# A change to a kernel

A Trainium2 kernel in raw Bass. Each change is traced through the code before it is run; then its result is given, and at the end why.

## The inputs

The reference program's inputs, by name, type and shape:

~~~text
x: float32 [32, 112, 256]
ctx_512: float32 [32, 375, 128]
g_xattn: float32 [1]
g_ffn: float32 [1]
L0_xattn_Wq: float32 [256, 1024]
L0_xattn_Wk: float32 [128, 1024]
L0_xattn_Wv: float32 [128, 1024]
L0_xattn_Wo: float32 [1024, 256]
L0_xattn_bo: float32 [256]
L0_ffn_router_w: float32 [256, 14]
L0_ffn_rms_w: float32 [14, 256]
L0_ffn_w1: float32 [14, 256, 512]
L0_ffn_w2: float32 [14, 512, 256]
L0_ffn_rms_w_s: float32 [2, 256]
L0_ffn_w1_s: float32 [2, 256, 512]
L0_ffn_w2_s: float32 [2, 512, 256]
~~~

## The kernel

This version passes the check below. Parts that the changes do not touch are left out, as marked.

~~~python
from contextlib import ExitStack
import numpy as np
import concourse.bass as bass
from concourse import mybir
ALU = mybir.AluOpType
ACT = mybir.ActivationFunctionType
F32 = mybir.dt.float32
F32R = mybir.dt.float32r
I32 = mybir.dt.int32
U32 = mybir.dt.uint32
AX = mybir.AxisListType.X
P = 128
B, N, D = 32, 112, 256
M, C = 375, 128
MC, MP = 3, 125
MW = M + 1
H, HD = 16, 64
PAIRS = B // 2
HW_ROW = D + 1
E, HID, TOPK, SHARED = 14, 512, 2, 2
TOK = B * N
# ... lines 22 to 24 left out
def need(eng, sem, value):
    if isinstance(value, int) and value <= 0:
        return
    eng.wait_ge(sem, value)
def apart(eng):
    eng.nop(nofuse=True)
def fuse_weights(nc, io, sb, banks):
    with ExitStack() as ctx:
        def buf(name, shape, dt=F32):
            return ctx.enter_context(nc.sbuf_tensor(name, shape, dt))
        def sem(name):
            return ctx.enter_context(nc.semaphore(name))
# ... lines 37 to 39 left out
        wo = buf("wo", [P, 8, D])
# ... lines 41 to 43 left out
        gates = buf("gates", [P, 2])
        loaded, gate_in = sem("fuse_loaded"), sem("gate_in")
        ident_ok, zeroed = sem("ident_ok"), sem("ident_zeroed")
# ... lines 47 to 53 stand in the diff
        def _(sp):
            sp.dma_start(wk[:], io["Wk"]).then_inc(loaded, 16)
            sp.dma_start(wq[:], io["Wq"].rearrange("(k p) n -> p k n", p=P)).then_inc(loaded, 16)
            sp.dma_start(wv[:], io["Wv"]).then_inc(loaded, 16)
            sp.dma_start(wo[:], io["Wo"].rearrange("(c p) n -> p c n", p=P)).then_inc(loaded, 16)
            sp.dma_start(gates[:, 0:1], io["g_xattn"].partition_broadcast(P)).then_inc(gate_in, 16)
            sp.dma_start(gates[:, 1:2], io["g_ffn"].partition_broadcast(P)).then_inc(gate_in, 16)
            sp.dma_start(sb["bo"][:], io["bo"].partition_broadcast(N)).then_inc(bias_in, 16)
        @block.gpsimd
        def _(pool):
            nc.gpsimd.memset(sb["ident"][:], 0.0).then_inc(zeroed, 1)
# ... lines 65 to 70 stand in the diff
            pool.wait_ge(bias_in, 16)
            pool.wait_ge(tanh_ok, 1)
            nc.gpsimd.tensor_scalar(sb["bo"][:], sb["bo"][:], sb["tanh_g"][0:N, 0:1], None, ALU.mult).then_inc(bias_ok, 1)
            pool.wait_ge(bias_ok, 1)
            pool.wait_ge(pad_ok, 4)
        def turn_sources():
            for i in range(2):
                yield wkT[:, 4 * i:4 * i + 4, :], [wk[:, c * P:(c + 1) * P] for c in range(4 * i, 4 * i + 4)]
            for i in range(2):
                yield wvT[:, 4 * i:4 * i + 4, :], [wv[:, c * P:(c + 1) * P] for c in range(4 * i, 4 * i + 4)]
# ... lines 81 to 84 left out
        def _(pe):
# ... lines 86 to 89 left out
                    last = nc.tensor.transpose(banks[i][:, j * P:(j + 1) * P], src, sb["ident"][:])
# ... lines 91 to 112 left out
        def _(act):
            act.wait_ge(gate_in, 32)
            nc.scalar.activation(sb["tanh_g"][:], gates[:], ACT.Tanh).then_inc(tanh_ok, 1)
            act.wait_ge(tanh_ok, 1)
            for i in range(16):
                act.wait_ge(fused, i + 1)
                scale = HD ** -0.5 if i < 8 else sb["tanh_g"][:, 0:1]
                nc.scalar.activation(fused_part("hi", i), fused_bank(i), ACT.Copy, scale=scale).then_inc(fused_hi, 1)
        @block.vector
        def _(dve):
            for i, (dst, _) in enumerate(turn_sources()):
                dve.wait_ge(turned, i + 1)
                nc.vector.tensor_copy(dst, banks[i][:, :]).then_inc(turned_out, 1)
            dve.wait_ge(tanh_ok, 1)
            for i in range(16):
                dve.wait_ge(fused_hi, i + 1)
                scale = HD ** -0.5 if i < 8 else sb["tanh_g"][:, 0:1]
                nc.vector.scalar_tensor_tensor(out=fused_part("lo", i), in0=fused_bank(i), scalar=scale,
                                               in1=fused_part("hi", i).bitcast(F32), op0=ALU.mult,
                                               op1=ALU.subtract).then_inc(fused_lo, 1)
def attend(nc, io, sb, banks):
    with ExitStack() as ctx:
        def buf(name, shape, dt=F32):
            return ctx.enter_context(nc.sbuf_tensor(name, shape, dt))
        def sem(name):
            return ctx.enter_context(nc.semaphore(name))
# ... lines 139 to 148 left out
        pT = {q: buf("pT_" + q, [MP, 2, MC, 4 * N], F32R) for q in ("hi", "lo")}
        zT = {q: buf("zT_" + q, [P, 2, 4 * N], F32R) for q in ("hi", "lo")}
# ... lines 151 to 155 left out
        rs = buf("rs", [N, 4, 2])
        stats2 = buf("stats2", [N, 6])
        mv2 = buf("mv2", [N, 2])
# ... lines 159 to 165 stand in the diff
        h_stored = [sem(f"h_stored{b}") for b in range(2)]
        res_ready, kv_hi_ready, kv_lo_ready = sem("res_ready"), sem("kv_hi_ready"), sem("kv_lo_ready")
        side_done, side_hi, side_lo = sem("side_done"), sem("side_hi"), sem("side_lo")
# ... lines 169 to 179 left out
        Z, O, SIDE = banks[5], banks[6], banks[7]
        ident = sb["ident"]
        JOBS = [(3, "q", 4), (7, "q", 5), (9, "q", 6), (11, "q", 7), (13, "kv", 1), (16, "xT", 0), (19, "q", 0),
# ... lines 183 to 207 left out
        block = ctx.enter_context(nc.Block())
# ... lines 209 to 214 left out
        def _(sp):
# ... lines 216 to 220 left out
            def load_kv(p, b):
# ... lines 222 to 227 left out
                src = io["ctx"][bass.ds(bi, 1)].rearrange("b (p c) d -> p (b c d)", c=MC)
                sp.dma_start(kv_in[:, b, :], src).then_inc(kv_landed[b], 16)
            def load_res(p, b):
# ... lines 231 to 233 left out
                src = io["x"][bass.ds(bi, 1)].rearrange("b n d -> n (b d)")
                sp.dma_start(x_res[:, b, :], src).then_inc(res_landed[b], 16)
            def store(bi, b):
                sp.wait_ge(h_ready, 2 * bi + 2)
                apart(sp)
                sp.dma_start(io["x2_rows"][bass.ds(bi * N, N)], x2[:, b, :]).then_inc(x_stored[b], 16)
                sp.dma_start(io["h_rows"][bass.ds(bi * N, N)], hrow[:, b, :]).then_inc(h_stored[b], 16)
            load_x(0)
            load_kv(0, 0)
# ... lines 243 to 248 stand in the diff
                    load_x(p + 1)
                    load_kv(p + 1, 0)
                    load_kv(p + 1, 1)
                if not first:
                    load_res(p, 1)
                    store(2 * p - 1, 1)
                if not last:
                    load_res(p + 1, 0)
# ... lines 257 to 262 stand in the diff
        @block.gpsimd
        def _(pool):
            def split_context(p, b):
# ... lines 266 to 268 left out
                apart(pool)
                nc.gpsimd.tensor_copy(kv["hi"][:, b, :], kv_in[:, b, :]).then_inc(kv_hi_ready, 1)
                pool.wait_ge(kv_hi_ready, bi + 1)
                nc.gpsimd.tensor_tensor(kv["lo"][:, b, :], kv_in[:, b, :], kv["hi"][:, b, :].bitcast(F32),
                                        ALU.subtract).then_inc(kv_lo_ready, 1)
            def add_bias(p, b):
                pool.wait_ge(res_landed[b], 16 * p + 16)
                nc.gpsimd.tensor_tensor(x_res[:, b, :], x_res[:, b, :], sb["bo"][:], ALU.add).then_inc(res_ready, 1)
            def newton(r, sem, base):
                nc.gpsimd.tensor_tensor(r[:, 1, :], r[:, 2, :], r[:, 2, :], ALU.mult).then_inc(sem, 1)
                pool.wait_ge(sem, base + 1)
                nc.gpsimd.tensor_tensor(r[:, 1, :], r[:, 1, :], r[:, 0, :], ALU.mult).then_inc(sem, 1)
                pool.wait_ge(sem, base + 2)
                apart(pool)
                nc.gpsimd.tensor_scalar(r[:, 1, :], r[:, 1, :], -0.5, 1.5, ALU.mult, ALU.add).then_inc(sem, 1)
# ... lines 284 to 302 left out
            def body(p, jobs):
                first = isinstance(p, int) and p == 0
                split_context(p, 0)
                add_bias(p, 0)
                if XT in jobs:
                    ln_root(p + 1)
                split_context(p, 1)
                if not first:
                    ln2_root(2 * p - 1)
                add_bias(p, 1)
                ln2_root(2 * p)
# ... lines 314 to 316 left out
        def _(pe):
# ... lines 318 to 321 left out
            def side(p, k):
                _, kind, u = JOBS[k]
                bank = SIDE
# ... lines 325 to 392 left out
            def body(p, jobs):
# ... lines 394 to 416 left out
        def _(act):
            def side(p, k):
                _, kind, u = JOBS[k]
                bank = SIDE
# ... lines 421 to 461 left out
            def body(p, jobs):
# ... lines 463 to 490 left out
        def _(dve):
            def low(dst, src, hi):
                return nc.vector.tensor_tensor(dst, src, hi.bitcast(F32), ALU.subtract)
            def side(p, k):
                _, kind, u = JOBS[k]
                bank = SIDE
# ... lines 497 to 517 left out
            def turned(p, s):
                dve.wait_ge(pT_hi, steps(p, s) + 1)
                at = (s // 4) % 2, slice(None), slice((s % 4) * N, (s % 4 + 1) * N)
# ... lines 521 to 565 left out
            def body(p, jobs):
# ... lines 567 to 607 left out
SHARED_BUFS = [("ident", [P, P], F32), ("tanh_g", [P, 2], F32), ("bo", [N, D], F32),
               ("kvT_hi", [P, 2, MW], F32R), ("kvT_lo", [P, 2, MW], F32R),
               ("wqk_hi", [P, H, 2 * C], F32R), ("wqk_lo", [P, H, 2 * C], F32R),
# ... lines 611 to 616 stand in the diff
            return ctx.enter_context(nc.sbuf_tensor(name, shape, dt))
        def sem(name):
            return ctx.enter_context(nc.semaphore(name))
        h_in = buf("h_in", [P, 2, 4, HW_ROW])
        rw = buf("rw", [P, 2, E])
        rwp = {q: buf("rw_" + q, [P, 2, E], F32R) for q in ("hi", "lo")}
        hT = {q: sb["hT_" + q] for q in ("hi", "lo")}
        logitT = buf("logitT", [E, 2, 4 * P])
        logit = buf("logit", [P, TILES, E])
# ... lines 626 to 633 left out
        pick = [sb[f"pick{k}"] for k in range(TOPK)]
        weight = [sb[f"weight{k}"] for k in range(TOPK)]
        h_landed = [sem(f"rows_landed{b}") for b in range(2)]
# ... lines 637 to 639 left out
        code_made, step, exp_done = sem("code_made"), sem("route_step"), sem("gate_exp_done")
# ... lines 641 to 647 left out
        block = ctx.enter_context(nc.Block())
        @block.sync
        def _(sp):
            sp.dma_start(rw[:], io["router_w"].rearrange("(k p) e -> p k e", p=P)).then_inc(rw_landed, 16)
            rows = io["h_rows"].rearrange("(g t p) d -> p g t d", p=P, t=4)
            def body(g, b, i=None):
                if i is not None or g > 1:
                    sp.wait_ge(l_ready, g - 1)
                    apart(sp)
                sp.dma_start(h_in[:, b, :, :], rows[:, bass.ds(g, 1), :, :].rearrange("p g t d -> p (g t) d")
                             ).then_inc(h_landed[b], 16)
            loop_over_groups(sp, body)
        @block.gpsimd
        def _(pool):
            nc.gpsimd.iota(code_i[:], pattern=[[-1, E]], base=E, channel_multiplier=0).then_inc(code_made, 1)
# ... lines 663 to 665 left out
        def _(pe):
# ... lines 667 to 675 left out
            def logits(g, b):
                pe.wait_ge(hT_lo_ready, 2 * g + 2)
                at = bass.ds(4 * P * g, 4 * P)
# ... lines 679 to 689 left out
            def body(g, b, i=None):
                turn(g, b, i)
                if i is not None or g > 0:
                    logits(g - 1, 1 - b)
# ... lines 694 to 696 left out
        def _(act):
            def body(g, b, i=None):
                for k in range(2):
                    act.wait_ge(turned, 2 * g + k + 1)
                    nc.scalar.copy(hT["hi"][:, k, bass.ds(4 * P * g, 4 * P)], banks[2 * b + k][:, :]).then_inc(hT_hi_ready, 1)
            nc.scalar.preload_act_table_set("natural_log_exp_and_others")
            loop_over_groups(act, body)
            act.wait_ge(step, 2)
            nc.scalar.activation(prob[:], logit[:], ACT.Exp).then_inc(exp_done, 1)
        @block.vector
        def _(dve):
# ... lines 708 to 719 left out
            nc.vector.tensor_copy(rwp["hi"][:], rw[:]).then_inc(rw_hi_ready, 1)
            dve.wait_ge(rw_hi_ready, 1)
            nc.vector.tensor_tensor(rwp["lo"][:], rw[:], rwp["hi"][:].bitcast(F32), ALU.subtract).then_inc(rw_lo_ready, 1)
            def body(g, b, i=None):
                for k in range(2):
                    at = bass.ds(4 * P * g, 4 * P)
                    dve.wait_ge(hT_hi_ready, 2 * g + k + 1)
                    nc.vector.tensor_tensor(hT["lo"][:, k, at], banks[2 * b + k][:, :], hT["hi"][:, k, at].bitcast(F32),
                                            ALU.subtract).then_inc(hT_lo_ready, 1)
                if i is not None or g > 0:
                    logits(g - 1, 1 - b)
            loop_over_groups(dve, body)
            logits(GROUPS - 1, 0)
            def wide(t):
                return t[:].unsqueeze(2).to_broadcast([P, TILES, E])
# ... lines 735 to 748 left out
            for k in range(TOPK):
                dve.wait_ge(step, n)
                nc.vector.tensor_reduce(top[k][:], prob[:], AX, ALU.max).then_inc(step, 1)
                dve.wait_ge(step, n + 1)
                nc.vector.tensor_tensor(tie[:], prob[:], wide(top[k]), ALU.is_equal).then_inc(step, 1)
                dve.wait_ge(step, n + 2)
                nc.vector.tensor_tensor(tie[:], tie[:], codes, ALU.mult).then_inc(step, 1)
                dve.wait_ge(step, n + 3)
                nc.vector.tensor_reduce(first_code[:], tie[:], AX, ALU.max).then_inc(step, 1)
                dve.wait_ge(step, n + 4)
                nc.vector.tensor_tensor(pick[k][:], codes, wide(first_code), ALU.is_equal).then_inc(step, 1)
                n += 5
                if k == 0:
                    dve.wait_ge(step, n)
                    nc.vector.scalar_tensor_tensor(out=prob[:], in0=pick[0][:], scalar=-2.0, in1=prob[:], op0=ALU.mult,
                                                   op1=ALU.add).then_inc(step, 1)
                    n += 1
            dve.wait_ge(step, n)
            nc.vector.scalar_tensor_tensor(out=rowsum[:], in0=top[0][:], scalar=TOP_EPS, in1=top[1][:], op0=ALU.add,
                                           op1=ALU.add).then_inc(step, 1)
            dve.wait_ge(step, n + 1)
            nc.vector.reciprocal(rowsum[:], rowsum[:]).then_inc(step, 1)
            dve.wait_ge(step, n + 2)
            for k in range(TOPK):
# ... lines 773 to 809 stand in the diff
            with eng.Fori(1, GROUPS) as g:
                body(g)
        block = ctx.enter_context(nc.Block())
# ... lines 813 to 828 stand in the diff
            def hidden(g, e):
                item = 2 * g + e
                for j in range(4):
                    if not (isinstance(g, int) and item == 0):
                        pe.wait_ge(silu_done, 4 * (item - 1) + j + 1)
                    for n, (k, (w, h)) in enumerate((k, q) for k in range(2) for q in products):
                        last = nc.tensor.matmul(H_BANK[j][:, :], w1[w][:, e, k, j * P:(j + 1) * P],
                                                hT[h][:, k, bass.ds(4 * P * g, 4 * P)], start=n == 0, stop=n == 5)
                    last.then_inc(h_done, 1)
            def output(item, e):
                pe.wait_ge(hid_lo, 4 * item + 4)
                if not (isinstance(item, int) and item < 2):
                    pe.wait_ge(acc_done, 4 * (item - 2) + 4)
                for t in range(4):
# ... lines 843 to 846 left out
                    if t % 2:
                        last.then_inc(o_done, 1)
            pe.wait_ge(w_lo, 6)
            def body(g):
                hidden(g, 0)
                if not (isinstance(g, int) and g == 0):
                    output(2 * g - 1, 1)
                hidden(g, 1)
                output(2 * g, 0)
            loop_over_groups(pe, body)
            output(2 * GROUPS - 1, 1)
        def weight_parts():
# ... lines 859 to 865 stand in the diff
            for n, (e, dst, src, scale) in enumerate(weight_parts()):
                act.wait_ge(w_landed, 32 * e + 32)
                nc.scalar.activation(dst["hi"], src, ACT.Copy, scale=scale).then_inc(w_hi, 1)
            def body(g):
                for e in range(2):
                    item = 2 * g + e
                    for j in range(4):
                        act.wait_ge(h_done, 4 * item + j + 1)
                        if not (isinstance(g, int) and 4 * item + j < 2):
                            act.wait_ge(hid_lo, 4 * item + j - 1)
                        nc.scalar.activation(hs[:, j % 2, :], H_BANK[j][:, :], ACT.Silu).then_inc(silu_done, 1)
                        act.wait_ge(silu_done, 4 * item + j + 1)
                        if not (isinstance(g, int) and g == 0):
                            act.wait_ge(o_done, 2 * item - 2)
                        nc.scalar.copy(hid["hi"][:, e, j, :], hs[:, j % 2, :]).then_inc(hid_hi, 1)
            loop_over_groups(act, body)
        @block.vector
        def _(dve):
            for n, (e, dst, src, scale) in enumerate(weight_parts()):
                dve.wait_ge(w_hi, n + 1)
                nc.vector.scalar_tensor_tensor(out=dst["lo"], in0=src, scalar=scale, in1=dst["hi"].bitcast(F32),
                                               op0=ALU.mult, op1=ALU.subtract).then_inc(w_lo, 1)
            def accumulate(item, g, e):
                for t in range(4):
                    dve.wait_ge(o_done, 2 * item + t // 2 + 1)
                    if e:
# ... lines 892 to 904 stand in the diff
                    if not (isinstance(g, int) and g == 0):
                        accumulate(item - 2, g - 1, e)
                    for j in range(4):
                        dve.wait_ge(hid_hi, 4 * item + j + 1)
                        nc.vector.tensor_tensor(hid["lo"][:, e, j, :], hs[:, j % 2, :],
                                                hid["hi"][:, e, j, :].bitcast(F32), ALU.subtract).then_inc(hid_lo, 1)
            loop_over_groups(dve, body)
# ... lines 912 to 932 stand in the diff
        sb = {n: keep(n, s, dt) for n, s, dt in KEPT}
        banks = [ctx.enter_context(nc.psum_tensor(f"bank{i}", [P, 512], F32)) for i in range(8)]
        with ExitStack() as ctx2:
            for n, s, dt in SHARED_BUFS:
                if n not in sb:
                    sb[n] = ctx2.enter_context(nc.sbuf_tensor("attend_" + n, s, dt))
            fuse_weights(nc, io, sb, banks)
            attend(nc, io, sb, banks)
# ... lines 941 to 958 stand in the diff
         ("rms_w_s", "L0_ffn_rms_w_s"), ("w1_s", "L0_ffn_w1_s"), ("w2_s", "L0_ffn_w2_s")]
def kernel(**inputs):
# ... lines 961 to 963 left out
    arrays, io = {}, {}
    for short, name in NAMES:
# ... lines 966 to 972 stand in the diff
~~~

## The check

Each version is built for the chip and then run in the instruction-level simulator with its race detector on. The run must end, and the outputs must be finite and agree with the reference within bounds. A version can fail by a data race, a semaphore race, a deadlock, NaN or inf, wrong values, a read of memory that it has not written, or a refusal by the build. The simulator fills memory that was never written with NaN and refuses most reads of bytes that still belong to an earlier tile. The race detector takes semaphore waits and drains, with what follows from them, as order. Queue order serves between TensorE's matmuls and transposes, except in the row-tile case below; on another engine it does not order a compute instruction's write after an earlier compute instruction's read, whatever the distance. It also counts as data races, when nothing orders them, two engines on one PSUM bank and 32-partition quadrant, reads included; two matmuls from different row tiles of one tiling mode into one bank and quadrant; and two Pool instructions in which different Q7 cores both read or both write the same 16 partitions, the cores being counted from each operand's start partition. A wait on an engine's compute instruction covers its earlier compute instructions. Most reads of SBUF or PSUM bytes last written under another tensor's name are refused, padding included.

## Change 1, to the kernel above

~~~diff
--- before.py
+++ after.py
@@ -47,7 +47,7 @@
         turned, turned_out = sem("weights_turned"), sem("turned_out")
         fused, fused_hi, fused_lo = sem("fused"), sem("fused_hi"), sem("fused_lo")
         tanh_ok, pad_ok = sem("tanh_ok"), sem("pad_ok")
-        bias_in, bias_ok = sem("bias_in"), sem("bias_ok")
+        bias_in, bias_ok, fill_ok = sem("bias_in"), sem("bias_ok"), sem("fill_ok")
         block = ctx.enter_context(nc.Block())
         groups = [(4 * i + par, 4 * i + par + 2) for i in range(4) for par in (0, 1)]
         @block.sync
@@ -65,6 +65,11 @@
             pool.wait_ge(zeroed, 1)
             nc.gpsimd.affine_select(out=sb["ident"][:], in_=sb["ident"][:], compare_op=ALU.not_equal, fill=1.0,
                                     base=0, pattern=[[-1, P]], channel_multiplier=1).then_inc(ident_ok, 1)
+            nc.gpsimd.memset(sb["fill"][:], 0.0).then_inc(zeroed, 1)
+            pool.wait_ge(zeroed, 2)
+            nc.gpsimd.iota(sb["fill"][:, D:D + 1].bitcast(I32), pattern=[[0, 1]], base=TOK, channel_multiplier=1
+                           ).then_inc(fill_ok, 1)
+            pool.wait_ge(fill_ok, 1)
             for part in ("kvT_hi", "kvT_lo"):
                 for b in range(2):
                     nc.gpsimd.memset(sb[part][:, b, M:MW].bitcast(F32), 0.0).then_inc(pad_ok, 1)
@@ -159,7 +164,7 @@
         rs2 = buf("rs2", [N, 4, 2])
         x2 = buf("x2", [N, 2, D])
         hrow = buf("hrow", [N, 2, HW_ROW])
-        x_landed = sem("x_landed")
+        x_landed, slots_filled = sem("x_landed"), sem("slots_filled")
         res_landed = [sem(f"res_landed{b}") for b in range(2)]
         kv_landed = [sem(f"kv_landed{b}") for b in range(2)]
         x_stored = [sem(f"x_stored{b}") for b in range(2)]
@@ -243,6 +248,8 @@
             load_kv(0, 1)
             load_res(0, 0)
             load_res(0, 1)
+            empty = sb["fill"][:].unsqueeze(1).to_broadcast([P, SLOT_TILES, ROW])
+            sp.dma_start(io["sorted"].rearrange("(t p) d -> p t d", p=P), empty).then_inc(slots_filled, 16)
             def body(p, jobs):
                 first, last = isinstance(p, int) and p == 0, XT not in jobs
                 if not last:
@@ -257,6 +264,7 @@
                 store(2 * p, 0)
             body_over_pairs(sp, body)
             store(B - 1, 1)
+            sp.wait_ge(slots_filled, 16)
             for b in range(2):
                 sp.wait_ge(x_stored[b], 16 * PAIRS)
                 sp.wait_ge(h_stored[b], 16 * PAIRS)
@@ -611,6 +619,11 @@
                ("wvo_hi", [P, H, D], F32R), ("wvo_lo", [P, H, D], F32R)]
 TILES = TOK // P
 GROUPS = TILES // 4
+SLOT_TILES = (TOK * TOPK + E * (P - 1)) // P
+SLOT_TILES += SLOT_TILES % 2
+ROW = D + 2
+WSIZE = 2 * HID + 4 * D
+EARLY = 3
 def route(nc, io, sb, banks):
     with ExitStack() as ctx:
         def buf(name, shape, dt=F32):
@@ -773,37 +786,138 @@
                 nc.vector.scalar_tensor_tensor(out=weight[k][:], in0=top[k][:], scalar=sb["tanh_g"][:, 1:2],
                                                in1=rowsum[:], op0=ALU.mult, op1=ALU.mult).then_inc(step, 1)
             dve.wait_ge(step, n + 4)
-def gate_matrix(nc, sb):
-    with nc.semaphore("gate_step") as step, nc.sbuf_tensor("gate_part", [P, TILES, E], F32) as part, nc.Block() as block:
+def plan(nc, io, sb, banks):
+    with ExitStack() as ctx:
+        def buf(name, shape, dt=F32):
+            return ctx.enter_context(nc.sbuf_tensor(name, shape, dt))
+        def sem(name):
+            return ctx.enter_context(nc.semaphore(name))
+        both = buf("both", [P, TILES, E])
+        ones = buf("ones", [P, P])
+        above = buf("above", [P, P])
+        smaller = buf("smaller", [P, E, E])
+        scan = [buf(f"scan{i}", [P, TILES, E]) for i in range(2)]
+        pos = buf("pos", [P, TILES, E])
+        count = buf("count", [P, E])
+        count_i = buf("count_i", [P, E], I32)
+        tiles = buf("tiles", [P, E])
+        weighed = buf("weighed", [P, E, E])
+        offset = buf("offset", [P, E])
+        slot = buf("slot", [P, TILES, TOPK])
+        tile_i = buf("tile_i", [1, SLOT_TILES], I32)
+        tile_f = buf("tile_f", [1, SLOT_TILES])
+        begun = buf("begun", [1, SLOT_TILES, E])
+        owner = buf("owner", [1, SLOT_TILES])
+        consts, step, counted, meta_ok = sem("plan_consts"), sem("plan_step"), sem("counted"), sem("meta_ok")
+        block = ctx.enter_context(nc.Block())
+        @block.gpsimd
+        def _(pool):
+            nc.gpsimd.memset(ones[:], 1.0).then_inc(consts, 1)
+            nc.gpsimd.memset(above[:], 1.0).then_inc(consts, 1)
+            pool.wait_ge(consts, 2)
+            nc.gpsimd.affine_select(out=above[:], in_=above[:], compare_op=ALU.is_ge, fill=0.0, base=-1,
+                                    pattern=[[1, P]], channel_multiplier=-1).then_inc(consts, 1)
+            nc.gpsimd.memset(smaller[:], 1.0).then_inc(consts, 1)
+            pool.wait_ge(consts, 4)
+            nc.gpsimd.affine_select(out=smaller[:], in_=smaller[:], compare_op=ALU.is_ge, fill=0.0, base=-1,
+                                    pattern=[[1, E], [-1, E]], channel_multiplier=0).then_inc(consts, 1)
+            nc.gpsimd.iota(tile_i[:], pattern=[[1, SLOT_TILES]], base=0, channel_multiplier=0).then_inc(consts, 1)
+            for k in range(TOPK):
+                nc.gpsimd.iota(sb["meta"][:, :, k, 0].bitcast(I32), pattern=[[P, TILES]], base=0,
+                               channel_multiplier=1).then_inc(meta_ok, 1)
+            pool.wait_ge(meta_ok, 2)
+        @block.tensor
+        def _(pe):
+            pe.wait_ge(consts, 3)
+            pe.wait_ge(step, 1)
+            for lhs, bank in ((above, banks[0]), (ones, banks[1])):
+                nc.tensor.matmul(bank[:, 0:TILES * E], lhs[:], both[:].rearrange("p t e -> p (t e)"), start=True,
+                                 stop=True).then_inc(counted, 1)
         @block.vector
         def _(dve):
-            def wide(t):
-                return t[:].unsqueeze(2).to_broadcast([P, TILES, E])
-            nc.vector.tensor_tensor(sb["gate"][:], sb["pick0"][:], wide(sb["weight0"]), ALU.mult).then_inc(step, 1)
-            nc.vector.tensor_tensor(part[:], sb["pick1"][:], wide(sb["weight1"]), ALU.mult).then_inc(step, 1)
-            dve.wait_ge(step, 2)
-            nc.vector.tensor_tensor(sb["gate"][:], sb["gate"][:], part[:], ALU.add).then_inc(step, 1)
-            dve.wait_ge(step, 3)
-def expert_pair(nc, io, sb, banks, name, pair, shared):
+            def by_tile(t):
+                return t[:].unsqueeze(1).to_broadcast([P, TILES, E])
+            nc.vector.tensor_tensor(both[:], sb["pick0"][:], sb["pick1"][:], ALU.add).then_inc(step, 1)
+            for k in range(TOPK):
+                nc.vector.tensor_copy(sb["meta"][:, :, k, 1], sb[f"weight{k}"][:]).then_inc(step, 1)
+            dve.wait_ge(consts, 6)
+            nc.vector.tensor_copy(tile_f[:], tile_i[:]).then_inc(step, 1)
+            nc.vector.memset(scan[0][:, 0:1, :], 0.0).then_inc(step, 1)
+            dve.wait_ge(counted, 2)
+            total = banks[1][:, 0:TILES * E].rearrange("p (t e) -> p t e", e=E)
+            nc.vector.tensor_copy(scan[0][:, 1:TILES, :], total[:, 0:TILES - 1, :]).then_inc(step, 1)
+            nc.vector.tensor_reduce(count[:], total.rearrange("p t e -> p e t"), AX, ALU.add).then_inc(step, 1)
+            dve.wait_ge(step, 7)
+            nc.vector.tensor_scalar(count[:], count[:], float(P - 1), None, ALU.add).then_inc(step, 1)
+            dve.wait_ge(step, 8)
+            nc.vector.tensor_copy(count_i[:], count[:]).then_inc(step, 1)
+            dve.wait_ge(step, 9)
+            nc.vector.tensor_scalar(count_i[:], count_i[:], 7, None, ALU.arith_shift_right).then_inc(step, 1)
+            dve.wait_ge(step, 10)
+            nc.vector.tensor_copy(tiles[:], count_i[:]).then_inc(step, 1)
+            dve.wait_ge(step, 11)
+            nc.vector.tensor_tensor(weighed[:], smaller[:], tiles[:].unsqueeze(1).to_broadcast([P, E, E]), ALU.mult
+                                    ).then_inc(step, 1)
+            dve.wait_ge(step, 12)
+            nc.vector.tensor_reduce(offset[:], weighed[:], AX, ALU.add).then_inc(step, 1)
+            dve.wait_ge(step, 13)
+            nc.vector.tensor_tensor(begun[:], tile_f[:].unsqueeze(2).to_broadcast([1, SLOT_TILES, E]),
+                                    offset[0:1, :].unsqueeze(1).to_broadcast([1, SLOT_TILES, E]), ALU.is_ge
+                                    ).then_inc(step, 1)
+            dve.wait_ge(step, 14)
+            nc.vector.tensor_reduce(owner[:], begun[:], AX, ALU.add).then_inc(step, 1)
+            dve.wait_ge(step, 15)
+            nc.vector.tensor_scalar(owner[:], owner[:], -1.0, None, ALU.add).then_inc(step, 1)
+            dve.wait_ge(step, 16)
+            nc.vector.tensor_copy(sb["expert_of"][:], owner[:]).then_inc(step, 1)
+            n, src = 17, 0
+            for shift in (1, 2, 4, 8, 16):
+                old, new = scan[src], scan[1 - src]
+                dve.wait_ge(step, n)
+                nc.vector.tensor_tensor(new[:, shift:, :], old[:, shift:, :], old[:, 0:TILES - shift, :], ALU.add
+                                        ).then_inc(step, 1)
+                nc.vector.tensor_copy(new[:, 0:shift, :], old[:, 0:shift, :]).then_inc(step, 1)
+                n, src = n + 2, 1 - src
+            dve.wait_ge(step, n)
+            nc.vector.tensor_tensor(pos[:], scan[src][:], banks[0][:, 0:TILES * E].rearrange("p (t e) -> p t e", e=E),
+                                    ALU.add).then_inc(step, 1)
+            nc.vector.tensor_scalar(offset[:], offset[:], float(P), None, ALU.mult).then_inc(step, 1)
+            dve.wait_ge(step, n + 2)
+            nc.vector.tensor_tensor(pos[:], pos[:], by_tile(offset), ALU.add).then_inc(step, 1)
+            dve.wait_ge(step, n + 3)
+            for k in range(TOPK):
+                nc.vector.tensor_tensor(scan[k][:], pos[:], sb[f"pick{k}"][:], ALU.mult).then_inc(step, 1)
+            for k in range(TOPK):
+                dve.wait_ge(step, n + 4 + k)
+                nc.vector.tensor_reduce(slot[:, :, k], scan[k][:], AX, ALU.add).then_inc(step, 1)
+            dve.wait_ge(step, n + 7)
+            nc.vector.tensor_copy(sb["slot"][:], slot[:]).then_inc(step, 1)
+            dve.wait_ge(step, n + 8)
+def shared_experts(nc, io, sb, banks):
     with ExitStack() as ctx:
         def buf(what, shape, dt=F32):
-            return ctx.enter_context(nc.sbuf_tensor(f"{name}_{what}", shape, dt))
+            return ctx.enter_context(nc.sbuf_tensor("shared_" + what, shape, dt))
         def sem(what):
-            return ctx.enter_context(nc.semaphore(f"{name}_{what}"))
+            return ctx.enter_context(nc.semaphore("shared_" + what))
         w1_in = buf("w1_in", [P, 2, HID])
         w2_in = buf("w2_in", [P, 4, D])
         rms = buf("rms", [P, 2, 2])
-        w1 = {q: buf("w1_" + q, [P, 2, 2, HID], F32R) for q in ("hi", "lo")}
-        w2 = {q: buf("w2_" + q, [P, 2, 4, D], F32R) for q in ("hi", "lo")}
+        w1 = {q: sb["w1s_" + q] for q in ("hi", "lo")}
+        w2 = {q: sb["w2s_" + q] for q in ("hi", "lo")}
         hs = buf("silu", [P, 2, 4 * P])
         hid = {q: buf("hid_" + q, [P, 2, 4, 4 * P], F32R) for q in ("hi", "lo")}
         hT = {q: sb["hT_" + q] for q in ("hi", "lo")}
-        acc = sb["acc"]
+        acc = buf("acc", [P, TILES, D])
+        rows = buf("rows", [P, 2, 4, TOPK, ROW])
         w_landed, rms_landed = sem("w_landed"), sem("rms_landed")
         w_hi, w_lo = sem("w_hi_ready"), sem("w_lo_ready")
         h_done, silu_done, hid_hi, hid_lo = sem("h_done"), sem("silu_done"), sem("hid_hi"), sem("hid_lo")
         o_done, acc_done = sem("o_done"), sem("acc_done")
-        suffix = "_s" if shared else ""
+        index = buf("index", [P, 2, 4, TOPK], U32)
+        acc_landed, out_stored = sem("acc_landed"), sem("out_stored")
+        rows_landed = [sem(f"rows_landed{b}") for b in range(2)]
+        rows_sent = [sem(f"rows_sent{b}") for b in range(2)]
+        meta_set = sem("meta_set")
         H_BANK, O_BANK = banks[0:4], banks[4:8]
         def loop_over_groups(eng, body):
             body(0)
@@ -813,16 +927,68 @@
         @block.sync
         def _(sp):
             for e in range(2):
-                sp.dma_start(rms[:, e, :], io["rms_w" + suffix][2 * pair + e].rearrange("(k p) -> p k", p=P),
-                             allow_slow_non_contiguous=True
-                             ).then_inc(rms_landed, 16)
+                sp.dma_start(rms[:, e, :], io["rms_w_s"][e].rearrange("(k p) -> p k", p=P),
+                             allow_slow_non_contiguous=True).then_inc(rms_landed, 16)
+            x2 = io["x2_rows"].rearrange("(t p) d -> p t d", p=P)
+            h = io["h_rows"].rearrange("(t p) d -> p t d", p=P)
+            out = io["out"][0:TOK].rearrange("(t p) d -> p t d", p=P)
             for e in range(2):
                 if e:
                     sp.wait_ge(w_lo, 3)
-                sp.dma_start(w1_in[:], io["w1" + suffix][2 * pair + e].rearrange("(k p) n -> p k n", p=P)
-                             ).then_inc(w_landed, 16)
-                sp.dma_start(w2_in[:], io["w2" + suffix][2 * pair + e].rearrange("(j p) n -> p j n", p=P)
-                             ).then_inc(w_landed, 16)
+                sp.dma_start(w1_in[:], io["w1_s"][e].rearrange("(k p) n -> p k n", p=P)).then_inc(w_landed, 16)
+                sp.dma_start(w2_in[:], io["w2_s"][e].rearrange("(j p) n -> p j n", p=P)).then_inc(w_landed, 16)
+            sp.dma_start(acc[:], x2).then_inc(acc_landed, 16)
+            sp.dma_start(io["out"][TOK:TOK + P], sb["fill"][:, 0:D]).then_inc(out_stored, 16)
+            def load_rows(g, b):
+                for k in range(TOPK):
+                    sp.dma_start(rows[:, b, :, k, 0:D], h[:, bass.ds(4 * g, 4), 0:D]).then_inc(rows_landed[b], 16)
+            load_rows(0, 0)
+            load_rows(1, 1)
+            load_experts(sp, io, sb, range(EARLY))
+            def body(g, b, i=None):
+                if not (isinstance(g, int) and g == GROUPS - 1):
+                    pass
+                sp.wait_ge(acc_done, 8 * g + 8)
+                apart(sp)
+                sp.dma_start(out[:, bass.ds(4 * g, 4), :], acc[:, bass.ds(4 * g, 4), :]).then_inc(out_stored, 16)
+            def more_rows(g, b, i):
+                sp.wait_ge(rows_sent[b], 16 * 8 * (i + 1))
+                apart(sp)
+                load_rows(g + 2, b)
+            more_rows(0, 0, 0)
+            body(0, 0)
+            more_rows(1, 1, 0)
+            body(1, 1)
+            more_rows(2, 0, 1)
+            body(2, 0)
+            more_rows(3, 1, 1)
+            body(3, 1)
+            more_rows(4, 0, 2)
+            for g in range(4, GROUPS):
+                body(g, g % 2)
+            sp.wait_ge(out_stored, 16 * (GROUPS + 1))
+        @block.gpsimd
+        def _(pool):
+            def body(g, b, i=None):
+                before = g // 2 if i is None else i
+                pool.wait_ge(rows_landed[b], 32 * before + 32)
+                apart(pool)
+                nc.gpsimd.tensor_copy(rows[:, b, :, :, D:ROW], sb["meta"][:, bass.ds(4 * g, 4), :, :]).then_inc(meta_set, 1)
+                nc.gpsimd.tensor_copy(index[:, b, :, :], sb["slot"][:, bass.ds(4 * g, 4), :]).then_inc(meta_set, 1)
+                pool.wait_ge(meta_set, 2 * g + 2)
+                apart(pool)
+                for t in range(4):
+                    for k in range(TOPK):
+                        nc.gpsimd.indirect_dma_start(io["sorted"], bass.IndirectOffsetOnAxis(ap=index[:, b, t, k:k + 1], axis=0),
+                                                     rows[:, b, t, k, :], None).then_inc(rows_sent[b], 16)
+            body(0, 0)
+            body(1, 1)
+            with pool.Fori(1, GROUPS // 2) as i:
+                body(2 * i, 0, i)
+                body(2 * i + 1, 1, i)
+            body(GROUPS - 1, 0)
+            pool.wait_ge(rows_sent[0], 16 * 8 * 4)
+            pool.wait_ge(rows_sent[1], 16 * 8 * 3)
         @block.tensor
         def _(pe):
             products = [("hi", "hi"), ("lo", "hi"), ("hi", "lo")]
@@ -859,7 +1025,7 @@
             for e in range(2):
                 for k in range(2):
                     yield e, {q: w1[q][:, e, k, :] for q in w1}, w1_in[:, k, :], rms[:, e, k:k + 1]
-                yield e, {q: w2[q][:, e, :, :] for q in w2}, w2_in[:], sb["tanh_g"][:, 1:2] if shared else 1.0
+                yield e, {q: w2[q][:, e, :, :] for q in w2}, w2_in[:], sb["tanh_g"][:, 1:2]
         @block.scalar
         def _(act):
             act.wait_ge(rms_landed, 32)
@@ -892,13 +1058,8 @@
                         dve.wait_ge(acc_done, 4 * item + t - 3)
                     out = O_BANK[2 * e + t // 2][:, (t % 2) * D:(t % 2 + 1) * D]
                     tile_ = acc[:, bass.ds(4 * g + t, 1), :].rearrange("p t d -> p (t d)")
-                    if shared:
-                        nc.vector.tensor_tensor(tile_, out, tile_, ALU.add).then_inc(acc_done, 1)
-                    else:
-                        gate = sb["gate"][:, bass.ds(4 * g + t, 1), 2 * pair + e]
-                        apart(dve)
-                        nc.vector.scalar_tensor_tensor(out=tile_, in0=out, scalar=gate, in1=tile_, op0=ALU.mult,
-                                                       op1=ALU.add).then_inc(acc_done, 1)
+                    nc.vector.tensor_tensor(tile_, out, tile_, ALU.add).then_inc(acc_done, 1)
+            dve.wait_ge(acc_landed, 16)
             def body(g):
                 for e in range(2):
                     item = 2 * g + e
@@ -912,21 +1073,193 @@
             for e in range(2):
                 accumulate(2 * GROUPS - 2 + e, GROUPS - 1, e)
             dve.wait_ge(acc_done, 8 * GROUPS)
-def load_residual(nc, io, sb):
-    with nc.semaphore("residual_landed") as landed, nc.Block() as block:
+def load_experts(sp, io, sb, experts):
+    for e in experts:
+        w = sb["weights"][:, e, :]
+        sp.dma_start(w[:, 0:2 * HID].rearrange("p (k n) -> p k n", k=2),
+                     io["w1"][e].rearrange("(k p) n -> p k n", p=P)).then_inc(sb["w_landed"][e], 16)
+        sp.dma_start(w[:, 2 * HID:].rearrange("p (j n) -> p j n", j=4),
+                     io["w2"][e].rearrange("(j p) n -> p j n", p=P)).then_inc(sb["w_landed"][e], 16)
+def routed_experts(nc, io, sb, banks):
+    with ExitStack() as ctx:
+        def buf(name, shape, dt=F32):
+            return ctx.enter_context(nc.sbuf_tensor("routed_" + name, shape, dt))
+        def sem(name):
+            return ctx.enter_context(nc.semaphore("routed_" + name))
+        weights, expert_of = sb["weights"], sb["expert_of"]
+        meta = buf("meta", [P, SLOT_TILES, 2])
+        rms = buf("rms", [P, 2, E])
+        h_in = buf("h_in", [P, 2, D])
+        hT = buf("hT", [P, 2, 2, P])
+        hs = buf("silu", [P, 2, HID])
+        hidT = buf("hidT", [P, 2, 4, P])
+        y = buf("y", [P, 2, D])
+        index = buf("index", [P, 2], U32)
+        h_landed = [sem(f"h_landed{b}") for b in range(2)]
+        meta_landed, rms_landed, w_ready = sem("meta_landed"), sem("rms_landed"), sem("w_ready")
+        h_turned, hT_ready = sem("h_turned"), sem("hT_ready")
+        hid_done, silu_ready, hid_turned, hidT_ready = sem("hid_done"), sem("silu_ready"), sem("hid_turned"), sem("hidT_ready")
+        index_set = sem("index_set")
+        o_done, y_ready, y_added = sem("o_done"), sem("y_ready"), sem("y_added")
+        HT_BANK, H_BANK, T_BANK, O_BANK = banks[0:2], banks[2:4], banks[4:6], banks[6:8]
+        rows = io["sorted"].rearrange("(t p) d -> p t d", p=P)
+        def loop_over_tiles(eng, body):
+            body(0, 0, 0)
+            body(1, 1, 0)
+            with eng.Fori(1, SLOT_TILES // 2 - 1) as i:
+                body(2 * i, 0, i)
+                body(2 * i + 1, 1, i)
+            body(SLOT_TILES - 2, 0, SLOT_TILES // 2 - 1)
+            body(SLOT_TILES - 1, 1, SLOT_TILES // 2 - 1)
+        def early(t, n):
+            return isinstance(t, int) and t < n
+        def final(t, n):
+            return isinstance(t, int) and t >= SLOT_TILES - n
+        block = ctx.enter_context(nc.Block())
         @block.sync
         def _(sp):
-            sp.dma_start(sb["acc"][:], io["x2_rows"].rearrange("(t p) d -> p t d", p=P)).then_inc(landed, 16)
-            sp.wait_ge(landed, 16)
-def store_out(nc, io, sb):
-    with nc.semaphore("out_stored") as stored, nc.Block() as block:
-        @block.sync
-        def _(sp):
-            sp.dma_start(io["out"].rearrange("(t p) d -> p t d", p=P), sb["acc"][:]).then_inc(stored, 16)
-            sp.wait_ge(stored, 16)
+            for k in range(2):
+                sp.dma_start(rms[:, k, :], io["rms_w"][:, k * P:(k + 1) * P].rearrange("e p -> p e"),
+                             allow_slow_non_contiguous=True).then_inc(rms_landed, 16)
+            sp.dma_start(meta[:], rows[:, :, D:ROW]).then_inc(meta_landed, 16)
+            load_experts(sp, io, sb, range(EARLY, E))
+            for e in range(E):
+                sp.wait_ge(sb["w_landed"][e], 32)
+                sp.nop(nofuse=True).then_inc(w_ready, 1)
+        @block.gpsimd
+        def _(pool):
+            pool.wait_ge(meta_landed, 16)
+            def body(t, b, i):
+                nc.gpsimd.tensor_copy(index[:, b:b + 1], meta[:, bass.ds(t, 1), 0].bitcast(U32)).then_inc(index_set, 1)
+                pool.wait_ge(index_set, t + 1)
+                pool.wait_ge(y_ready, t + 1)
+                if not early(t, 1):
+                    pool.wait_ge(y_added, 16 * t)
+                apart(pool)
+                nc.gpsimd.indirect_dma_start(io["out"], bass.IndirectOffsetOnAxis(ap=index[:, b:b + 1], axis=0), y[:, b, :], None,
+                                             compute_op=ALU.add).then_inc(y_added, 16)
+            loop_over_tiles(pool, body)
+            pool.wait_ge(y_added, 16 * SLOT_TILES)
+        @block.tensor
+        def _(pe):
+            def turn_rows(t, b, i):
+                pe.wait_ge(h_landed[b], 16 * i + 16)
+                if not early(t, 2):
+                    pe.wait_ge(hT_ready, 2 * t - 2)
+                for k in range(2):
+                    last = nc.tensor.transpose(HT_BANK[b][:, k * P:(k + 1) * P], h_in[:, b, k * P:(k + 1) * P],
+                                               sb["ident"][:])
+                last.then_inc(h_turned, 1)
+            def hidden(t, b):
+                e = pe.value_load(expert_of[0:1, bass.ds(t, 1)], min_val=0, max_val=E - 1)
+                pe.wait_ge(w_ready, e + 1)
+                pe.wait_ge(hT_ready, 2 * t + 2)
+                if not early(t, 2):
+                    pe.wait_ge(silu_ready, t - 1)
+                for k in range(2):
+                    last = nc.tensor.matmul(H_BANK[b][:, :], hT[:, b, k, :],
+                                            weights[:, bass.ds(e, 1), k * HID:(k + 1) * HID].rearrange("p e n -> p (e n)"),
+                                            start=k == 0, stop=k == 1)
+                last.then_inc(hid_done, 1)
+                return e
+            def turn_hidden(t, b):
+                pe.wait_ge(silu_ready, t + 1)
+                if not early(t, 2):
+                    pe.wait_ge(hidT_ready, t - 1)
+                for j in range(4):
+                    last = nc.tensor.transpose(T_BANK[b][:, j * P:(j + 1) * P], hs[:, b, j * P:(j + 1) * P], sb["ident"][:])
+                last.then_inc(hid_turned, 1)
+            def output(t, b):
+                e = pe.value_load(expert_of[0:1, bass.ds(t, 1)], min_val=0, max_val=E - 1)
+                pe.wait_ge(hidT_ready, t + 1)
+                if not early(t, 2):
+                    pe.wait_ge(y_ready, t - 1)
+                for j in range(4):
+                    at = slice(2 * HID + j * D, 2 * HID + (j + 1) * D)
+                    last = nc.tensor.matmul(O_BANK[b][:, 0:D], hidT[:, b, j, :],
+                                            weights[:, bass.ds(e, 1), at].rearrange("p e n -> p (e n)"),
+                                            start=j == 0, stop=j == 3)
+                last.then_inc(o_done, 1)
+            def body(t, b, i):
+                hidden(t, b)
+                if not final(t, 1):
+                    turn_rows(t + 1, 1 - b, i + b)
+                if not early(t, 1):
+                    output(t - 1, 1 - b)
+                turn_hidden(t, b)
+            turn_rows(0, 0, 0)
+            loop_over_tiles(pe, body)
+            output(SLOT_TILES - 1, 1)
+        @block.scalar
+        def _(act):
+            def load_rows(t, b):
+                act.dma_start(h_in[:, b, :], rows[:, bass.ds(t, 1), 0:D].rearrange("p t d -> p (t d)")).then_inc(h_landed[b], 16)
+            load_rows(0, 0)
+            load_rows(1, 1)
+            def body(t, b, i):
+                act.wait_ge(hid_done, t + 1)
+                if not early(t, 2):
+                    act.wait_ge(hid_turned, t - 1)
+                nc.scalar.activation(hs[:, b, :], H_BANK[b][:, :], ACT.Silu).then_inc(silu_ready, 1)
+                if not final(t, 2):
+                    act.wait_ge(h_turned, t + 1)
+                    apart(act)
+                    load_rows(t + 2, b)
+            loop_over_tiles(act, body)
+        @block.vector
+        def _(dve):
+            dve.wait_ge(rms_landed, 32)
+            dve.wait_ge(meta_landed, 16)
+            def rows_out(t, b):
+                e = dve.value_load(expert_of[0:1, bass.ds(t, 1)], min_val=0, max_val=E - 1)
+                dve.wait_ge(h_turned, t + 1)
+                if not early(t, 2):
+                    dve.wait_ge(hid_done, t - 1)
+                apart(dve)
+                for k in range(2):
+                    nc.vector.tensor_scalar(hT[:, b, k, :], HT_BANK[b][:, k * P:(k + 1) * P], rms[:, k, bass.ds(e, 1)],
+                                            None, ALU.mult).then_inc(hT_ready, 1)
+            def hidden_out(t, b):
+                dve.wait_ge(hid_turned, t + 1)
+                if not early(t, 2):
+                    dve.wait_ge(o_done, t - 1)
+                nc.vector.tensor_copy(hidT[:, b, :, :], T_BANK[b][:, :].rearrange("p (j n) -> p j n", j=4)).then_inc(hidT_ready, 1)
+            def scale(t, b):
+                dve.wait_ge(o_done, t + 1)
+                if not early(t, 2):
+                    dve.wait_ge(y_added, 16 * t - 16)
+                apart(dve)
+                nc.vector.tensor_scalar(y[:, b, :], O_BANK[b][:, 0:D], meta[:, bass.ds(t, 1), 1], None, ALU.mult
+                                        ).then_inc(y_ready, 1)
+            def body(t, b, i):
+                if not final(t, 1):
+                    rows_out(t + 1, 1 - b)
+                if not early(t, 1):
+                    scale(t - 1, 1 - b)
+                hidden_out(t, b)
+            rows_out(0, 0)
+            loop_over_tiles(dve, body)
+            scale(SLOT_TILES - 1, 1)
+def mix(nc, io, sb, banks):
+    with ExitStack() as ctx:
+        sb["w_landed"] = [ctx.enter_context(nc.semaphore(f"expert{e}_landed")) for e in range(E)]
+        at = EARLY * WSIZE
+        for name, shape in (("hT_hi", [P, 2, TOK]), ("hT_lo", [P, 2, TOK]),
+                            ("w1s_hi", [P, SHARED, 2, HID]), ("w1s_lo", [P, SHARED, 2, HID]),
+                            ("w2s_hi", [P, SHARED, 4, D]), ("w2s_lo", [P, SHARED, 4, D])):
+            sb[name] = nc.alloc_sbuf_tensor_at("beside_" + name, shape, F32R, offset=sb["weights_at"] + 4 * at)
+            at += int(np.prod(shape[1:]))
+        assert at <= E * WSIZE
+        route(nc, io, sb, banks)
+        plan(nc, io, sb, banks)
+        shared_experts(nc, io, sb, banks)
+        routed_experts(nc, io, sb, banks)
+def scratch(nc, io):
+    for name, shape in (("x2_rows", (TOK, D)), ("h_rows", (TOK, HW_ROW)), ("sorted", (SLOT_TILES * P, ROW))):
+        if name not in io:
+            io[name] = nc.dram_tensor(name, shape, F32).ap()
 def build(nc, io):
-    io["x2_rows"] = nc.dram_tensor("x2_rows", (TOK, D), F32).ap()
-    io["h_rows"] = nc.dram_tensor("h_rows", (TOK, HW_ROW), F32).ap()
+    scratch(nc, io)
     with ExitStack() as ctx:
         def keep(name, shape, dt=F32):
             return ctx.enter_context(nc.sbuf_tensor("keep_" + name, shape, dt))
@@ -940,19 +1273,13 @@
             attend(nc, io, sb, banks)
         for n, s, dt in MIX_BUFS:
             sb[n] = keep(n, s, dt)
+            if n == "weights":
+                sb["weights_at"] = nc.sbuf_base - 4 * E * WSIZE
         mix(nc, io, sb, banks)
-def mix(nc, io, sb, banks):
-    route(nc, io, sb, banks)
-    gate_matrix(nc, sb)
-    load_residual(nc, io, sb)
-    expert_pair(nc, io, sb, banks, "shared", 0, True)
-    for pair in range(E // 2):
-        expert_pair(nc, io, sb, banks, f"routed{pair}", pair, False)
-    store_out(nc, io, sb)
-KEPT = [("ident", [P, P], F32), ("tanh_g", [P, 2], F32)]
-MIX_BUFS = [("hT_hi", [P, 2, TOK], F32R), ("hT_lo", [P, 2, TOK], F32R), ("acc", [P, TILES, D], F32),
-            ("pick0", [P, TILES, E], F32), ("pick1", [P, TILES, E], F32),
-            ("weight0", [P, TILES], F32), ("weight1", [P, TILES], F32), ("gate", [P, TILES, E], F32)]
+KEPT = [("ident", [P, P], F32), ("tanh_g", [P, 2], F32), ("fill", [P, ROW], F32)]
+MIX_BUFS = [("weights", [P, E, WSIZE], F32), ("pick0", [P, TILES, E], F32), ("pick1", [P, TILES, E], F32),
+            ("weight0", [P, TILES], F32), ("weight1", [P, TILES], F32), ("meta", [P, TILES, TOPK, 2], F32),
+            ("slot", [P, TILES, TOPK], U32), ("expert_of", [1, SLOT_TILES], I32)]
 NAMES = [("x", "x"), ("ctx", "ctx_512"), ("g_xattn", "g_xattn"), ("g_ffn", "g_ffn"), ("Wq", "L0_xattn_Wq"),
          ("Wk", "L0_xattn_Wk"), ("Wv", "L0_xattn_Wv"), ("Wo", "L0_xattn_Wo"), ("bo", "L0_xattn_bo"),
          ("router_w", "L0_ffn_router_w"), ("rms_w", "L0_ffn_rms_w"), ("w1", "L0_ffn_w1"), ("w2", "L0_ffn_w2"),
@@ -966,7 +1293,7 @@
         a = np.ascontiguousarray(inputs[name])
         arrays["in_" + short] = a
         io[short] = nc.dram_tensor("in_" + short, a.shape, mybir.dt.from_np(a.dtype), kind="ExternalInput").ap()
-    io["out"] = nc.dram_tensor("out", (TOK, D), F32, kind="ExternalOutput").ap()
+    io["out"] = nc.dram_tensor("out", (TOK + P, D), F32, kind="ExternalOutput").ap()
     build(nc, io)
     r = run_bass_kernel_spmd(nc, [arrays], core_ids=[0])
-    return r.results[0]["out"].reshape(B, N, D)
+    return r.results[0]["out"][0:TOK].reshape(B, N, D)
~~~

### Trace

1. The hunks in order.
- `fuse_weights`: new semaphore `fill_ok`; Pool writes `sb["fill"]` [128,258] with a memset and an iota.
- `attend`: SP sends `fill`, broadcast, to DRAM `sorted`; semaphore `slots_filled`.
- Constants `SLOT_TILES`, `ROW`, `WSIZE`, `EARLY`.
- `plan` replaces `gate_matrix`: `both`, `scan`, `pos`, `offset`, banks 0 and 1, semaphores `consts`, `step`, `counted`, `meta_ok`.
- `shared_experts` replaces `expert_pair`: `acc` and `rows` local, scatter into `sorted`, stores to `out`.
- `weight_parts` and `accumulate` lose the routed branch; DVE waits `acc_landed`.
- `routed_experts`, `load_experts`, `scratch` are new and `mix` is rewritten; `load_residual` and `store_out` go.
- `KEPT`, `MIX_BUFS`, `weights_at`, and `out` of TOK+128 rows.

2. Fill. `zeroed` is 1 after the ident memset and 2 after the fill memset; `pool.wait_ge(zeroed, 2)` precedes the iota on column 256, and `fill_ok` is waited. Column 256 holds 3584+p as integer bits, column 257 holds 0.0. SP reads it one block later, under the same name. The destination covers 70·128 rows, about 560 runs per DMA engine, far below 65,535. `sp.wait_ge(slots_filled, 16)` stands before the end of `attend`, so the later scatter is ordered after it.

3. Constants. (7168 + 14·127)//128 = 8946//128 = 69, made even: 70. The sum of rounded-up expert counts is at most 69 tiles, so no slot leaves `sorted`. WSIZE is 2048.

4. Aliases. `at` starts at 6144 words. hT takes 2·7168 = 14336, w1s 2·2048, w2s 2·2048, ending at 28672 = 14·2048, so `assert at <= E * WSIZE` holds with equality. Experts 0 to 2 occupy words 0 to 6143, which none of these touch. `weights` is first in `MIX_BUFS`, and `nc.sbuf_base - 4 * E * WSIZE` is taken right after it. Experts 3 to 13 are loaded only in the routed block, after the shared block ends, and written as `weights` before PE reads them.

5. Space in `shared_experts`, per partition. Locals in words: 1024 + 1024 + 4 + 1024 + 8192 + 7168 + 4128 + 16 = 22580, or 90320 bytes. `weights` is 114688. Kept: 512 + 8 + 1032 + 3136 + 224 + 448 + 224 + 280 = 5864. The sum is 210872. The Trainium skill (SBUF) gives 224 KiB less 16 KiB on trn2, about 208 KiB, leaving about 1,900 bytes. About twenty tensors rounded to 32 bytes would not use that up. It fits, narrowly.

6. `plan` on Pool and PE. `consts`: ones 1, above 2, select 3, smaller 4, select 5, iota 6. PE waits 3, DVE waits 6, and each in-place select waits for its memset. `above` keeps 1 where j-p-1 >= 0, so the product counts earlier partitions. Each matmul has 392 columns, within one bank.

7. `plan` on DVE, counting `step`. both 1, weight copies 2 and 3, tile_f 4, memset 5, totals copy 6, count 7; then 8 to 17 one by one, each behind its predecessor's wait. Five scan rounds go from 17 to 27. `pos` is 28, `offset`·128 is 29, and `n + 2` = 29 is awaited. The sum is 30, the products 31 and 32, the slot reductions 33 and 34, the copy 35; the waits 30, 31, 32, 34, 35 match. After five rounds `src` is 1; overwriting `scan[1]` follows the wait that covers `pos`. Shifts to 16 cover 28 tiles. An empty expert ties in `offset`, and `owner` picks the largest index, which is the non-empty one; tail tiles give 13, inside `max_val`.

8. Do Pool and DVE collide on `meta`? Pool writes component 0, DVE component 1: different bytes. Both finish inside the block.

9. Scatter, GROUPS = 7. Pool handles g = 0, 1, then 2 to 5 in the loop, then 6 with `before` = 3. For g = 2 the wait is 64, the second pair of loads. SP's `more_rows` waits 128, 128, 256, 256, 384 and loads groups 2 to 6 into buffers 0, 1, 0, 1, 0. Is `index[:, b]` rewritten under a live scatter? Pool's g = 2 copy waits `rows_landed`, whose load SP issued after `rows_sent[0]` reached 128, so the old scatter has landed. Final waits 512 and 384 equal four and three groups of eight. Slots are distinct, so no two scatters name one row.

10. Shared accumulation. DVE waits `acc_landed` before the first add. SP reaches the `acc` load after `w_lo` 3, which needs expert 0's weights and the `rms` loads, all issued before that wait, so no cycle forms. Stores wait `8 * g + 8`, covering both experts of the group; `out_stored` ends at 16·8, seven stores and the zero rows. The removed `load_residual` and `store_out` waits are replaced by these.

11. Routed PE and DVE, first trips. PE turns tile 0, and hidden(0) waits hT 2 from `rows_out(0)`. PE body(1) calls turn_rows(2, 0, 1), waiting 32 on `h_landed[0]`, fed by ACT after `h_turned` 1. output(0) waits `hidT_ready` 1 from DVE body(0). Nothing waits on a later item of its own chain.

12. Middle trip, t = 10, buffer 0. hidden waits silu 9, which frees the bank of tile 8. turn_rows(11) waits hT 20, tile 9 read. output(9) waits `y_ready` 8, tile 7 read. turn_hidden waits `hidT_ready` 9. On DVE, rows_out(11) waits `hid_done` 10, scale(9) waits `y_added` 128 (tile 7's add landed), hidden_out waits `o_done` 9. ACT waits `hid_turned` 9 before `hs`. Each bank has one writer and one reader so ordered.

13. Last trips. The loop covers t = 2 to 67; 68 and 69 are explicit. `final(t, 2)` stops loads, `final(t, 1)` stops turns, and output(69) and scale(69) follow. Pool ends at 16·70.

14. Could accumulations lose additions? The Trainium skill (DMA) warns that unordered accumulates lose writes and repeated indices in one DMA keep one addend. `pool.wait_ge(y_added, 16 * t)` serialises the DMAs. Within a tile, tokens of one expert are distinct and padding names 3584+p, distinct per partition. Those rows were zeroed, and a padding product is 0·0. The index copy for tile t follows Pool's earlier wait for tile t-2's DMA.

15. Weights. SP raises `w_ready` after both loads of expert e; PE waits `e + 1`, e from `value_load`. Experts 0 to 2 were started earlier on the same per-expert semaphore, so 32 is full completion. Whether the builder takes every register-valued scalar here is not settled by the printed lines, though dynamic scalar slices have the shape of the removed `gate` operand.

16. Weighing. No count, order or written-byte check failed. The riskiest new access is the accumulating scatter into `out`, closed by the `y_added` wait and distinct indices. Remaining doubt lies in the narrow space, `attend`'s unseen total, and the treatment of indirect DMAs. The forecast is that it passes.

Verdict before the run: it passes the check (chance of passing: 77 in 100).

### Result

The version passed the check.

## Why change 1 passed

A near version was refused by the build:

~~~text
ValueError: Unable to balance aps with more than 3 dims for APs routed_rms and in_rms_w with shapes [128, 28, 1, 1] and [128, 2, 14, 1]; aps [[28, 128], [1, 28], [1, 1], [1, 1]] and [[1, 128], [128, 2], [256, 14], [1, 1]]
  line 1277, in build: mix(nc, io, sb, banks)
  line 1257, in mix: routed_experts(nc, io, sb, banks)
  line 1119, in routed_experts: @block.sync
  line 1122, in _: sp.dma_start(rms[:], io["rms_w"].rearrange("e (k p) -> p k e", p=P)).then_inc(rms_landed, 16)
~~~

From that version to this one:

~~~diff
--- before.py
+++ after.py
@@ -1119,6 +1119,7 @@
         @block.sync
         def _(sp):
-            with nc.allow_non_contiguous_dma(reason="a weight per partition"):
-                sp.dma_start(rms[:], io["rms_w"].rearrange("e (k p) -> p k e", p=P)).then_inc(rms_landed, 16)
+            for k in range(2):
+                sp.dma_start(rms[:, k, :], io["rms_w"][:, k * P:(k + 1) * P].rearrange("e p -> p e"),
+                             allow_slow_non_contiguous=True).then_inc(rms_landed, 16)
             sp.dma_start(meta[:], rows[:, :, D:ROW]).then_inc(meta_landed, 16)
             load_experts(sp, io, sb, range(EARLY, E))
@@ -1208,5 +1209,5 @@
         @block.vector
         def _(dve):
-            dve.wait_ge(rms_landed, 16)
+            dve.wait_ge(rms_landed, 32)
             dve.wait_ge(meta_landed, 16)
             def rows_out(t, b):
@@ -1243,12 +1244,10 @@
     with ExitStack() as ctx:
         sb["w_landed"] = [ctx.enter_context(nc.semaphore(f"expert{e}_landed")) for e in range(E)]
-        flat = sb["weights"][:].rearrange("p e n -> p (e n)")
         at = EARLY * WSIZE
-        for name, parts in (("hT_hi", 2), ("hT_lo", 2)):
-            sb[name] = flat[:, at:at + 2 * TOK].bitcast(F32R).rearrange("p (k n) -> p k n", k=2)
-            at += 2 * TOK
-        for name, k, n in (("w1s_hi", 2, HID), ("w1s_lo", 2, HID), ("w2s_hi", 4, D), ("w2s_lo", 4, D)):
-            sb[name] = flat[:, at:at + 2 * k * n].bitcast(F32R).rearrange("p (e k n) -> p e k n", e=SHARED, k=k)
-            at += 2 * k * n
+        for name, shape in (("hT_hi", [P, 2, TOK]), ("hT_lo", [P, 2, TOK]),
+                            ("w1s_hi", [P, SHARED, 2, HID]), ("w1s_lo", [P, SHARED, 2, HID]),
+                            ("w2s_hi", [P, SHARED, 4, D]), ("w2s_lo", [P, SHARED, 4, D])):
+            sb[name] = nc.alloc_sbuf_tensor_at("beside_" + name, shape, F32R, offset=sb["weights_at"] + 4 * at)
+            at += int(np.prod(shape[1:]))
         assert at <= E * WSIZE
         route(nc, io, sb, banks)
@@ -1275,4 +1274,6 @@
         for n, s, dt in MIX_BUFS:
             sb[n] = keep(n, s, dt)
+            if n == "weights":
+                sb["weights_at"] = nc.sbuf_base - 4 * E * WSIZE
         mix(nc, io, sb, banks)
 KEPT = [("ident", [P, P], F32), ("tanh_g", [P, 2], F32), ("fill", [P, ROW], F32)]
~~~

The place that broke in the near version is the load of the routed rms weights. There `rms` was one DMA from `io["rms_w"].rearrange("e (k p) -> p k e", p=P)`, and the message prints the source as `[[1, 128], [128, 2], [256, 14], [1, 1]]`: partition, k, expert and a unit step. The destination had folded k and expert into 28, so matching the two sides needs all four dims, and the builder refuses "more than 3 dims". The rule comes from the message.

The passing version sends two DMAs in `for k in range(2)`. By the same reading each source is partition, 14 experts and a unit step, three dims; this listing is derived, not printed. Each raises `rms_landed` by 16, and `dve.wait_ge(rms_landed, 32)` became the matching wait, so `rows_out` cannot read a half-loaded `rms`.

The aliased tensors also changed between the two versions. The message does not concern them, so no run shows what the old views would have done. In the passing code their end, 28672 words, equals `E * WSIZE`. The accumulating scatter is kept in order by `pool.wait_ge(y_added, 16 * t)`.

On a chip. No chip run of this version is shown, and a pass in the simulator leaves that open.

The trace in hindsight. The forecast was right. Steps 4, 5, 7, 9, 12 and 14 carry it; their numbers recount, among them 210872 bytes, 28672 words and `step` 35. The trace never examined the dims of the `rms` DMA, the place where the near version was refused. Step 15 left open whether the builder takes the register-valued scalars, and step 16 the narrow space and `attend`'s unseen total; the pass settles these for the build and the simulator. Step 5 guesses the padding, and `attend`'s total rests on left-out lines.

To carry over. When a load is rearranged across several axes, write out both access patterns after folding, the unit step included, and count the dims the two sides need in common; when one DMA becomes two, recount the semaphore value its readers wait for.
